# A change to a kernel

A Trainium2 kernel in raw Bass for eight cores. Each change is traced through the code before it is run; then its result is given, and at the end why.

## The inputs

The reference program's inputs, by name, type and shape, before any split over the cores:

~~~text
x: float32 [1, 96, 512, 512]
L0_conv_qkv_w: float32 [288, 96]
L0_conv_qkv_b: float32 [288]
L0_conv_dw_w: float32 [288, 1, 3, 3]
L0_conv_dw_b: float32 [288]
L0_conv_proj_w: float32 [96, 96]
L0_conv_proj_b: float32 [96]
L0_conv_temperature: float32 [6, 1, 1]
L0_conv_rel_bias_table: float32 [225, 6]
L0_ffn_W1: float32 [384, 96]
L0_ffn_b1: float32 [384]
L0_ffn_W2: float32 [96, 384]
L0_ffn_b2: float32 [96]
~~~

## The kernel

This version passes the check below. Parts that the changes do not touch are left out, as marked.

~~~python
import concourse.bass as bass
from concourse import mybir
from contextlib import ExitStack
FP32, FP16, FP8 = mybir.dt.float32, mybir.dt.float16, mybir.dt.float8e5
ALU, ACT, AX = mybir.AluOpType, mybir.ActivationFunctionType, mybir.AxisListType
CORES = 8
WS = 8
NP = WS * WS
NW = 8
PX = NW * NP
NQ = PX // 128
STEPS = (0, -1, 1)
XB = 4
CB = 2
OB = 2
def qkv_row_order(C, PC):
    rows = [range(0, C), range(2 * C, 2 * C + PC), range(C, 2 * C), range(2 * C + PC, 2 * C + 2 * PC),
            range(2 * C + 2 * PC, 3 * C)]
    return [i for r in rows for i in r]
def metaformer_block_kernel(nc, x_chan, x_pix, conv_rows, dw_taps, matrices, rel_table, out):
    N, C = x_chan.shape[0], x_chan.shape[1]
    HEADS = rel_table.shape[0]
    HD = C // HEADS
    PAIRS = HEADS // 2
    PC = 2 * HD
    KA = C + 1
    CONV = 3 * C
    WIDE = 2 * 128
    DY = 3 * CONV
    E = 128 - C
    KR = 3 * E + 6
    MT = (matrices.shape[1] - 128 - NW // 2 * PC - 7 - NP - C) // (1 + 128 + C)
    HID = MT * 128
    SIDE = 2 * WS - 1
    REL_RUN = (WS - 1) * SIDE + WS
    TILE_M = [C + PC, C + PC, PC]
    ctx = ExitStack()
    with ctx:
        ctx.enter_context(nc.allow_non_contiguous_dma(reason="small weights and the bias table"))
        def sb(name, shape, dt=FP32):
            return ctx.enter_context(nc.sbuf_tensor(name, shape, dt))
        def sem(name):
            return ctx.enter_context(nc.semaphore(name))
        mats = sb("mats", [128, matrices.shape[1]])
        at = 0
        def part(rows, cols):
            nonlocal at
            at += cols
            return mats[0:rows, at - cols:at]
# ... lines 50 to 52 left out
        edge_rows = part(128, NP)[3 * E:KR, :]
# ... lines 54 to 57 left out
        rows = sb("rows", [128, 3, C + 11])
# ... lines 59 to 86 left out
                    for n, w in (("st", 6), ("mv", 2), ("ln", 0), ("y", 0), ("ta", 0), ("tb", 0), ("r", 0),
                                 ("nb", 0), ("xn", C))} for i in (1, 2)]
        x1_pix = sb("x1_pix", [128, NQ, C])
        xa = sb("xa", [128, 2, PX], FP16)
        xb = sb("xb", [128, 2, PX], FP16)
        xr = sb("xr", [KR, 2, PX], FP16)
        q_sb = sb("q_sb", [C, 2, PX])
        k_sb = sb("k_sb", [C, 2, PX])
        v_sb = sb("v_sb", [C, XB, PX])
        qk_sq = sb("qk_sq", [C, 2, PX])
        qk_ss = sb("qk_ss", [C, 2, NW])
        qk_cl = sb("qk_cl", [C, 2, NW])
        qk_ln = sb("qk_ln", [C, 2, NW])
        qk_y = sb("qk_y", [C, 2, NW])
        qk_ta = sb("qk_ta", [C, 2, NW])
        qk_tb = sb("qk_tb", [C, 2, NW])
        qk_r = sb("qk_r", [C, 2, NW])
        qn = sb("qn", [C, 2, PX])
        kn = sb("kn", [C, PX])
# ... lines 106 to 130 left out
        conv_ps = [ctx.enter_context(nc.psum_tensor(f"conv_ps{j}", [128, PX], FP32)) for j in range(3)]
        turn_ps = ctx.enter_context(nc.psum_tensor("turn_ps", [128, 2, 512], FP32))
        wide_ps = ctx.enter_context(nc.psum_tensor("wide_ps", [128, 3, 512], FP32))
        s_rows, s_taps, s_mats, s_rel = sem("s_rows"), sem("s_taps"), sem("s_mats"), sem("s_rel")
        s_fill, s_prep, s_turned, s_wT = sem("s_fill"), sem("s_prep"), sem("s_turned"), sem("s_wT")
        s_fold, s_hi, s_lo, s_ffn = sem("s_fold"), sem("s_hi"), sem("s_lo"), sem("s_ffn")
        s_upper, s_w, s_bias, s_edge = sem("s_upper"), sem("s_w"), sem("s_bias"), sem("s_edge")
        s_shift, s_rel16 = sem("s_shift"), sem("s_rel16")
        s_middle = sem("s_middle")
        s_xc = [sem(f"s_xc{i}") for i in range(CB)]
        s_xp = [sem(f"s_xp{i}") for i in range(XB)]
        s_o = [sem(f"s_o{i}") for i in range(OB)]
        s_thirds = [sem(f"s_thirds{i}") for i in range(2)]
        s_kx = [sem(f"s_kx{i}") for i in range(2)]
        names = ("cva cvb cvc q_sb k_sb v0 v1 v2a v2s qsq ksq qss kss qkcl qkln qky qkta qktb qkr qn kn "
                 "tq tk qT kT sp p_sp z_sp rz_sp gps g_ch gm_ch gs_ch "
                 "e_ch z_ch rz_ch a_ch aT_ch vps vz ups u_sb attps att_sb yps x1 x2ps x2q hps h16 hb16 hq fps f16 "
                 "fb16 out xps1 xh_hi xh_lo xT2 xs2").split()
        names += [f"{n}{i}" for i in (1, 2) for n in ("st", "mv", "ln", "y", "ta", "tb", "r", "nb", "xn")]
        done = {n: sem("s_" + n) for n in names}
        def after(eng, name, unit, per=1):
            if 0 <= unit < N:
                eng.wait_ge(done[name], (unit + 1) * per)
        def after_latest(eng, *steps):
            for step in steps:
                if 0 <= step[1] < N:
                    return after(eng, *step)
        def live(unit):
            return 0 <= unit < N
        PARTS = [STEPS[i] + 1 for i in range(3)]
        UPPER_MOVES = 2
        MOVES = 8
        BIAS_MOVES = 3
        THIRDS = 5
        PARTED = HEADS
        def parted(eng, unit):
            if 0 <= unit < N:
                eng.wait_ge(s_kx[unit % 2], 16 * PARTED * (unit // 2 + 1))
        def grid(ap):
            return ap.rearrange("p (w r c) -> p w r c", r=WS, c=WS)
        def per_window(ap):
            return ap.rearrange("p (w n) -> p w n", n=NP)
        SLOTS = range(-5, N - 3)
        LAST_SLOTS = range(N - 3, N + 2)
        def units(t):
            return t + 5, t + 4, t + 3, t + 2, t + 1, t, t - 1
        def last_units(t):
            return *units(t)[3:], (t - 2 if t > LAST_SLOTS[0] else -1)
        FILLS = 6
        PREPS = 6
        TURNS = 6
        block = ctx.enter_context(nc.Block())
        @block.sync
        def _(sp):
            def load_pix(u):
                if live(u):
                    after(sp, "xn1", u - XB, NQ)
                    sp.dma_start(xp[:, u % XB, :, :], x_pix[u]).then_inc(s_xp[u % XB], 16)
            def load_chan(u):
                if live(u):
                    after(sp, "x1", u - CB)
                    sp.dma_start(xc[:, u % CB, :], x_chan[u]).then_inc(s_xc[u % CB], 16)
            def part_heads(n):
                after(sp, "kn", n)
                after(sp, "sp", n - 2, PAIRS)
                for h in range(HEADS):
                    rows_h = slice(h * HD, (h + 1) * HD)
                    sp.dma_start(kx[rows_h, n % 2, :, h % 2, :], per_window(kn[rows_h, :])).then_inc(s_kx[n % 2], 16)
            def move_thirds(a):
                after(sp, "xh_hi", a)
                side = a % 2
                sp.dma_start(xa[C:128, side, :], xa[E:2 * E, side, :]).then_inc(s_thirds[side], 16)
                sp.dma_start(xb[C:128, side, :], xa[0:E, side, :]).then_inc(s_thirds[side], 16)
                for dy in STEPS:
                    r0, r1 = max(0, -dy), WS - max(0, dy)
                    sp.dma_start(per_window(xr[(dy + 1) * E:(dy + 2) * E, side, :])[:, :, r0 * WS:r1 * WS],
                                 per_window(xa[2 * E:C, side, :])[:, :, (r0 + dy) * WS:(r1 + dy) * WS])\
                      .then_inc(s_thirds[side], 16)
            sp.dma_start(rows[:, :, :], conv_rows).then_inc(s_rows, 16)
            load_pix(0)
            sp.dma_start(dw_all[:, :, :].rearrange("p k o -> p (k o)"),
                         bass.AP(dw_taps.tensor, 0, [[0, KA], [1, 3 * DY]])).then_inc(s_taps, 16)
            load_pix(1)
            for half in range(2):
                for rn in range(WS):
                    p0 = half * NP + rn * WS
                    sp.dma_start(
                        rel_rows[p0:p0 + WS, :, 0:REL_RUN],
                        bass.AP(rel_table.tensor, rn * SIDE,
                                [[1, WS], [SIDE * SIDE, HEADS], [1, REL_RUN]])).then_inc(s_rel, 16)
            for u in range(2, XB):
                load_pix(u)
            sp.wait_ge(s_hi, 3)
            for dst in (conv_a, conv_b):
                sp.dma_start(dst[0:C, :, :], fold_hi[0:C, :, :]).then_inc(s_upper, 16)
            for dy in range(3):
                sp.dma_start(conv_r[3 * E + dy:3 * E + dy + 1, :], fold_hi[C:KA, dy, :]).then_inc(s_w, 16)
# ... lines 228 to 256 left out
        def _(act):
            act.dma_start(mats[:, :], matrices).then_inc(s_mats, 16)
            nc.scalar.preload_act_table_set("natural_log_exp_and_others")
            def guess(i, u):
                ln = ln_bufs[i - 1]
                after(act, f"mv{i}", u, NQ)
                nc.scalar.activation(ln["ln"][:, :], ln["mv"][:, :, 1], ACT.Ln, bias=eps_col[:, i - 1:i])\
                  .then_inc(done[f"ln{i}"], 1)
                after(act, f"ln{i}", u)
                nc.scalar.activation(ln["y"][:, :], ln["ln"][:, :], ACT.Exp, scale=-0.5).then_inc(done[f"y{i}"], 1)
            act.wait_ge(s_turned, TURNS)
            nc.scalar.activation(wT[:, :], turn_ps[0:KA, 0, 0:CONV], ACT.Copy).then_inc(s_wT, 1)
            act.wait_ge(s_fill, FILLS)
            guess(1, 0)
            for i, dy in enumerate(PARTS):
                act.wait_ge(s_fold, i + 1)
                nc.scalar.activation(fold_hi[:, dy, :], folded[:, dy, :], ACT.Copy).then_inc(s_hi, 1)
            def evacuate(u, j, dst, sq_half, name, sq_name, sum_name):
                nc.scalar.activation(dst[:, u % 2, :], conv_ps[j][0:C, :], ACT.Copy,
                                     scale=unscale[0:C, j:j + 1]).then_inc(done[name], 1)
                after(act, sum_name, u - 1)
                nc.scalar.activation(qk_sq[:, sq_half, :], conv_ps[j][0:C, :], ACT.Square,
                                     scale=unscale[0:C, j:j + 1]).then_inc(done[sq_name], 1)
            def evacuate_v(u, j):
                nc.scalar.activation(v_sb[j * PC:(j + 1) * PC, u % XB, :], conv_ps[j][C:C + PC, :], ACT.Copy,
                                     scale=unscale[C:C + PC, j:j + 1]).then_inc(done[f"v{j}"], 1)
            def spatial_exp(s, r):
                act.wait_ge(done["sp"], s * PAIRS + r + 1)
                nc.scalar.activation(p_sp[:, s % 2, r, :, :, :].rearrange("p w a n -> p (w a n)"), wide_ps[:, r, :],
                                     ACT.Exp).then_inc(done["p_sp"], 1)
            def weighted_v(m):
                after(act, "ups", m)
                nc.scalar.activation(u_sb[:, :].rearrange("p (w h n) -> p h w n", h=2, n=NP),
                                     wide_ps[0:C, 0:2, 0:PX // 2].rearrange("p h (w n) -> p h w n", n=NP),
                                     ACT.Copy).then_inc(done["u_sb"], 1)
            def guess_norms(n):
                after(act, "qkcl", n)
                nc.scalar.activation(qk_ln[:, :, :], qk_cl[:, :, :], ACT.Ln).then_inc(done["qkln"], 1)
                after(act, "qkln", n)
                nc.scalar.activation(qk_y[:, :, :], qk_ln[:, :, :], ACT.Exp, scale=-0.5)\
                  .then_inc(done["qky"], 1)
            def spatial_exps(s):
                after(act, "ups", s - 2)
                after(act, "z_sp", s - 2)
                for r in range(PAIRS):
                    spatial_exp(s, r)
            def channel_exp(s):
                after(act, "gs_ch", s)
                nc.scalar.activation(e_ch[:, :, :], gs_ch[:, :, :], ACT.Exp).then_inc(done["e_ch"], 1)
            def attended(m):
                after(act, "attps", m)
                nc.scalar.activation(att_sb[:, :], wide_ps[0:C, 1, :], ACT.Copy).then_inc(done["att_sb"], 1)
            def eight_bits(g, bank):
                after(act, "x2ps", g)
                nc.scalar.activation(x2q[:, :], conv_ps[bank][0:C, :], ACT.Copy, saturate=False)\
                  .then_inc(done["x2q"], 1)
            def hidden_sums(g):
                after(act, "hps", g)
                nc.scalar.activation(h16[:, :, :], wide_ps[:, :, :], ACT.Copy).then_inc(done["h16"], 1)
            def turned_qk(n):
                after(act, "tq", n)
                nc.scalar.activation(qT[:, :, :].rearrange("p a c -> p (a c)"), turn_ps[:, 0, 0:NQ * C],
                                     ACT.Copy).then_inc(done["qT"], 1)
                after(act, "tk", n)
                nc.scalar.activation(kT[:, :, :].rearrange("p a c -> p (a c)"), turn_ps[:, 1, 0:NQ * C],
                                     ACT.Copy).then_inc(done["kT"], 1)
            def hidden_bits(g):
                after(act, "hb16", g, MT)
                nc.scalar.activation(hq[:, :, :], hb16[:, :, :], ACT.Copy, saturate=False)\
                  .then_inc(done["hq"], 1)
            def attended_pixels(m):
                after(act, "xT2", m)
                nc.scalar.activation(x1_pix[:, :, :].rearrange("p j c -> p (j c)"), conv_ps[2][:, 0:NQ * C],
                                     ACT.Copy).then_inc(done["xs2"], 1)
            def network_sums(g, bank):
                after(act, "fps", g)
                after(act, "fb16", g - 1)
                nc.scalar.activation(f16[:, :], bank[0:C, :], ACT.Copy).then_inc(done["f16"], 1)
            for t in SLOTS:
                b, a, c, n, s, m, g = units(t)
                if live(n):
                    after(act, "cvb", n)
                    evacuate(n, 1, k_sb, 1, "k_sb", "ksq", "kss")
                    evacuate_v(n, 1)
                if live(c):
                    after(act, "cvc", c)
                    nc.scalar.activation(v_sb[2 * PC:C, c % XB, :], conv_ps[2][PC:2 * PC, :],
                                         ACT.Copy, scale=unscale[PC:2 * PC, 2:3]).then_inc(done["v2a"], 1)
                if live(m):
                    weighted_v(m)
                if live(n):
                    guess_norms(n)
                if live(s):
                    spatial_exps(s)
                if live(s):
                    channel_exp(s)
# ... lines 353 to 415 left out
        def _(dve):
            dve.wait_ge(s_rows, 16)
            for i, cols in enumerate((slice(0, KA), slice(C + 2, C + 11), slice(C + 1, C + 2))):
                last = nc.vector.tensor_reduce(row_max[:, :, i], rows[:, :, cols], AX.X, ALU.max,
                                               apply_absolute_value=True)
            last.then_inc(s_prep, 1)
            dve.wait_ge(s_prep, 1)
            nc.vector.tensor_tensor(row_scale[:, :], row_max[:, :, 0], row_max[:, :, 1], ALU.mult)\
# ... lines 424 to 435 left out
            last = nc.vector.tensor_tensor(b_scaled[:, :, C], rows[:, :, C + 1], row_inv[:, :], ALU.mult)
            last.then_inc(s_prep, 1)
            nc.vector.tensor_scalar(unscale[0:C, 0:1], row_scale[0:C, 0:1], float(HD) ** -0.5, None, ALU.mult)
            nc.vector.tensor_copy(unscale[C:128, 0:1], row_scale[C:128, 0:1])
            nc.vector.tensor_copy(unscale[:, 1:2], row_scale[:, 1:2])
            for p0 in range(0, 3 * PC, PC):
                nc.vector.tensor_copy(unscale[p0:p0 + PC, 2:3], row_scale[0:PC, 2:3])
            def statistics(i, u, src):
                ln = ln_bufs[i - 1]
                for j in range(NQ):
                    nc.vector.bn_stats(ln["st"][:, j, :], src(j)).then_inc(done[f"st{i}"], 1)
                after(dve, f"st{i}", u, NQ)
                for j in range(NQ):
                    nc.vector.bn_aggr(ln["mv"][:, j, :], ln["st"][:, j, :]).then_inc(done[f"mv{i}"], 1)
            def refine(i, u, step):
                ln, eps = ln_bufs[i - 1], (1e-6, 1e-5)[i - 1]
                if step == 0:
                    after(dve, f"y{i}", u)
                    nc.vector.scalar_tensor_tensor(ln["ta"][:, :], ln["y"][:, :], -0.5, ln["y"][:, :],
                                                   ALU.mult, ALU.mult).then_inc(done[f"ta{i}"], 1)
                if step == 1:
                    after(dve, f"ta{i}", u)
                    nc.vector.scalar_tensor_tensor(ln["tb"][:, :], ln["mv"][:, :, 1], eps, ln["ta"][:, :],
                                                   ALU.add, ALU.mult).then_inc(done[f"tb{i}"], 1)
                if step == 2:
                    after(dve, f"tb{i}", u)
                    after(dve, f"xn{i}", u - 1, NQ)
                    nc.vector.scalar_tensor_tensor(ln["r"][:, :], ln["tb"][:, :], 1.5, ln["y"][:, :],
                                                   ALU.add, ALU.mult).then_inc(done[f"r{i}"], 1)
                if step == 3:
                    after(dve, f"r{i}", u)
                    nc.vector.scalar_tensor_tensor(ln["nb"][:, :], ln["mv"][:, :, 0], -1.0, ln["r"][:, :],
                                                   ALU.mult, ALU.mult).then_inc(done[f"nb{i}"], 1)
            def sum_squares(n, half, sq_name, name):
                after(dve, sq_name, n)
                nc.vector.tensor_reduce(qk_ss[:, half, :], per_window(qk_sq[:, half, :]), AX.X, ALU.add)\
                  .then_inc(done[name], 1)
            def refine_all(u):
                for step in range(4):
                    refine(2, u, step)
            def refine_norms(u, step):
                if step == 0:
                    after(dve, "qky", u)
                    nc.vector.scalar_tensor_tensor(qk_ta[:, :, :], qk_y[:, :, :], -0.5, qk_y[:, :, :],
                                                   ALU.mult, ALU.mult).then_inc(done["qkta"], 1)
                if step == 1:
                    after(dve, "qkta", u)
                    nc.vector.tensor_tensor(qk_tb[:, :, :], qk_ta[:, :, :], qk_cl[:, :, :], ALU.mult)\
                      .then_inc(done["qktb"], 1)
                if step == 2:
                    after(dve, "qktb", u)
                    nc.vector.scalar_tensor_tensor(qk_r[:, :, :], qk_tb[:, :, :], 1.5, qk_y[:, :, :],
                                                   ALU.add, ALU.mult).then_inc(done["qkr"], 1)
            def unit_norm(n, j, dst, src, name):
                nc.vector.tensor_tensor(per_window(dst), per_window(src[:, n % 2, :]),
                                        qk_r[:, j, :].unsqueeze(2).to_broadcast([C, NW, NP]),
                                        ALU.mult).then_inc(done[name], 1)
            def fold(i, dy):
                def tiles(ap):
                    return ((ap[:, 0:3 * WIDE], 0, WIDE), (ap[:, 3 * WIDE:DY], WIDE, CONV))
                for (dst, o0, o1), (taps, _, _) in zip(tiles(folded[:, dy, :]), tiles(dw_all[:, dy, :])):
# ... lines 497 to 500 left out
                if i == 0:
                    last.then_inc(s_middle, 1)
                    dve.wait_ge(s_middle, 1)
                    for dst, o0, o1 in tiles(folded[:, dy, :]):
                        centre = dst[:, o1 - o0:2 * (o1 - o0)]
                        last = nc.vector.tensor_tensor(centre, centre, turn_ps[0:KA, 1, o0:o1], ALU.add)
                last.then_inc(s_fold, 1)
            def lower_half(i, dy):
                dve.wait_ge(s_hi, i + 1)
                nc.vector.tensor_tensor(fold_lo[:, dy, :], folded[:, dy, :], fold_hi[:, dy, :], ALU.subtract)\
                  .then_inc(s_lo, 1)
            def setup_between(b, s):
                if b == 0:
                    dve.wait_ge(s_wT, 1)
                    dve.wait_ge(s_taps, 16)
                    for i, dy in enumerate(PARTS):
                        fold(i, dy)
                        if i < 2:
                            refine(1, 0, 2 * i)
                            refine(1, 0, 2 * i + 1)
                    for i, dy in enumerate(PARTS):
                        lower_half(i, dy)
                    dve.wait_ge(s_mats, 16)
                    nc.vector.tensor_copy(xr[3 * E:KR, :, :].rearrange("p b (w n) -> p (b w) n", n=NP),
                                          edge_rows.unsqueeze(1).to_broadcast([KR - 3 * E, 2 * NW, NP]))\
                      .then_inc(s_edge, 1)
                if b == 1:
                    dve.wait_ge(s_rel, 16 * 2 * WS)
                    nc.vector.tensor_reduce(rel_max[:, :], rel_bias, AX.XY, ALU.max).then_inc(s_shift, 2)
                    dve.wait_ge(s_shift, 2)
                    for h in range(HEADS):
                        last = nc.vector.tensor_scalar(
                            rel_shift[:, h, :].rearrange("p (a b) -> p a b", b=WS), rel_bias[:, h, :, :],
                            rel_max[:, h:h + 1], None, ALU.subtract)
                    last.then_inc(s_shift, 1)
                    dve.wait_ge(s_shift, 3)
                    for half in range(2):
# ... lines 538 to 545 left out
                    nc.vector.tensor_copy(w1T[:, :], w1_f, saturate=False)
                    nc.vector.tensor_copy(w2T[:, :], w2_f, saturate=False).then_inc(s_ffn, 1)
                    dve.wait_ge(s_ffn, 2)
                    nc.vector.tensor_copy(b1_f[:, :], b1_q[:, :])
                    nc.vector.tensor_copy(b2_f[:, :], b2_q[:, :]).then_inc(s_ffn, 1)
                if s == 0:
                    dve.wait_ge(s_ffn, 3)
                    dve.wait_ge(s_fill, FILLS)
            def last_of_v(c, i):
                v2 = v_sb[2 * PC:C, c % XB, :].rearrange("p (k c) -> p k c", c=WS)
                p0, dst, src = ((0, slice(1, WS), slice(0, WS - 1)), (2 * PC, slice(0, WS - 1), slice(1, WS)))[i]
                if i == 0:
                    after(dve, "v2a", c)
                else:
                    dve.wait_ge(done["v2s"], c * 2 + 1)
                nc.vector.scalar_tensor_tensor(
                    v2[:, :, dst], conv_ps[2][p0:p0 + PC, :].rearrange("p (k c) -> p k c", c=WS)[:, :, src],
                    unscale[p0:p0 + PC, 2:3], v2[:, :, dst], ALU.mult, ALU.add).then_inc(done["v2s"], 1)
            def clamp_squares(n):
                after(dve, "kss", n)
                nc.vector.tensor_scalar(qk_cl[:, :, :], qk_ss[:, :, :], 1e-24, None, ALU.max)\
                  .then_inc(done["qkcl"], 1)
            def scale_scores(s):
                after(dve, "gps", s)
                nc.vector.scalar_tensor_tensor(
                    g_ch[:, :, :].rearrange("p (h w) c -> p h (w c)", h=2), turn_ps[0:C, :, 0:NW // 2 * PC],
                    temp_col, head_mask.unsqueeze(1).to_broadcast([C, 2, NW // 2 * PC]),
                    ALU.mult, ALU.add).then_inc(done["g_ch"], 1)
            def channel_max(s):
                after(dve, "g_ch", s)
                nc.vector.tensor_reduce(gm_ch[:, :], g_ch[:, :, :], AX.X, ALU.max).then_inc(done["gm_ch"], 1)
            def norm_q(n):
                after(dve, "sp", n - 2, PAIRS)
                after(dve, "tq", n - 2)
                after(dve, "qkr", n)
                unit_norm(n, 0, qn[:, n % 2, :], q_sb, "qn")
            def norm_k(n):
                after(dve, "tk", n - 1)
                parted(dve, n - 1)
                unit_norm(n, 1, kn[:, :], k_sb, "kn")
            def shift_scores(s):
                after(dve, "gm_ch", s)
                nc.vector.tensor_tensor(gs_ch[:, :, :], g_ch[:, :, :],
                                        gm_ch[:, :].unsqueeze(2).to_broadcast([C, NW, PC]),
                                        ALU.subtract).then_inc(done["gs_ch"], 1)
            def channel_sums(s):
                after(dve, "e_ch", s)
                nc.vector.tensor_reduce(z_ch[:, :], e_ch[:, :, :], AX.X, ALU.add).then_inc(done["z_ch"], 1)
            def channel_inverse(s):
                after(dve, "z_ch", s)
                nc.vector.reciprocal(rz_ch[:, :], z_ch[:, :]).then_inc(done["rz_ch"], 1)
            def channel_weights(s):
                after(dve, "rz_ch", s)
                nc.vector.tensor_tensor(a_ch[:, :, :], e_ch[:, :, :],
                                        rz_ch[:, :].unsqueeze(2).to_broadcast([C, NW, PC]),
                                        ALU.mult).then_inc(done["a_ch"], 1)
            def add_input(m):
                after(dve, "yps", m)
                dve.wait_ge(s_xc[m % CB], 16 * (m // CB + 1))
                after(dve, "out", m - 2)
                nc.vector.scalar_tensor_tensor(x1[:, m % 2, :], conv_ps[2][0:C, :], proj_bias,
                                               xc[:, m % CB, :], ALU.add, ALU.add).then_inc(done["x1"], 1)
            def hidden_bias(g):
                after(dve, "h16", g)
                for j in range(MT):
                    nc.vector.tensor_scalar(hb16[:, j, :], h16[:, j, :], b1_f[:, j:j + 1], 0.0,
                                            ALU.add, ALU.max).then_inc(done["hb16"], 1)
            def spatial_sums(s):
                after(dve, "p_sp", s, PAIRS)
                nc.vector.tensor_reduce(z_sp[:, :, :, :].rearrange("p r w a -> p (r w a)"),
                                        p_sp[:, s % 2, :, :, :, :].rearrange("p r w a n -> p (r w a) n"), AX.X, ALU.add)\
                  .then_inc(done["z_sp"], 1)
            def turn_weights(s):
                after(dve, "a_ch", s)
                nc.vector.transpose(aT_ch[:, s % 2, :, :].rearrange("p w c -> p (w c)"),
                                    a_ch[:, :, :].rearrange("p w d -> p (w d)")).then_inc(done["aT_ch"], 1)
            def spatial_inverse(s):
                after(dve, "z_sp", s)
                nc.vector.reciprocal(rz_sp[:, :, :, :], z_sp[:, :, :, :]).then_inc(done["rz_sp"], 1)
            def statistics_2(m):
                after(dve, "xs2", m)
                statistics(2, m, lambda j: x1_pix[:, j, :])
            def divide_v(s):
                after(dve, "rz_sp", s)
                after(dve, "vps", s)
                turned = turn_ps[:, 0, 0:NQ * C].rearrange("p (w r a d) -> p w r a d", r=PAIRS, a=2, d=HD)
                for par in range(2):
                    nc.vector.tensor_tensor(
                        vz[:, :, par, :].rearrange("p w (r a d) -> p w r a d", a=2, d=HD)[:, :, :, par, :],
                        turned[:, :, :, par, :],
                        rz_sp[:, :, :, par].rearrange("p r w -> p w r").unsqueeze(3)
                        .to_broadcast([128, NW // 2, PAIRS, HD]), ALU.mult).then_inc(done["vz"], 1)
            def network_bias(g):
                after(dve, "f16", g)
                after(dve, "out", g - 1)
                nc.vector.tensor_scalar(fb16[:, :], f16[:, :], b2_f[:, 0:1], None, ALU.add)\
                  .then_inc(done["fb16"], 1)
            for t in SLOTS:
# ... lines 644 to 672 left out
                if live(b):
                    dve.wait_ge(s_xp[b % XB], 16 * (b // XB + 1))
                    statistics(1, b, lambda j: xp[:, b % XB, j, :])
                if live(s):
# ... lines 677 to 742 left out
        def _(pool):
            fills = ((b_scaled[:, :, :], 0.0), (eps_col[:, 0:1], 1e-6), (eps_col[:, 1:2], 1e-5),
                     (xr[0:3 * E, :, :], 0.0), (kx[:, :, :, :, :], 0.0), (vz[:, :, :, :], 0.0))
            for i, (dst, value) in enumerate(fills):
                nc.gpsimd.memset(dst, value).then_inc(s_fill, 1)
                pool.wait_ge(s_fill, i + 1)
            def normalise(i, u, src):
                ln = ln_bufs[i - 1]
                after(pool, f"nb{i}", u)
                for j in range(NQ):
                    nc.gpsimd.tensor_scalar(ln["xn"][:, j, :], src(j), ln["r"][:, j:j + 1], ln["nb"][:, j:j + 1],
                                            ALU.mult, ALU.add).then_inc(done[f"xn{i}"], 1)
            def add_residual(g):
                after(pool, "fb16", g)
                if g >= OB:
                    pool.wait_ge(s_o[g % OB], 16 * (g // OB))
                nc.gpsimd.tensor_tensor(o_sb[:, g % OB, :], x1[:, g % 2, :], fb16[:, :], ALU.add)\
                  .then_inc(done["out"], 1)
            for t in SLOTS:
                b, a, c, n, s, m, g = units(t)
                if live(g):
                    normalise(2, g, lambda j: x1_pix[:, j, :])
                if live(a):
                    after(pool, "xps1", a - 1)
                    normalise(1, a, lambda j: xp[:, a % XB, j, :])
                if live(g):
                    add_residual(g)
            for t in LAST_SLOTS:
                n, s, m, g, f = last_units(t)
                if live(n):
                    normalise(2, g, lambda j: x1_pix[:, j, :])
                if live(f):
                    add_residual(f)
                if live(m):
                    after(pool, "x2ps", g)
                    normalise(2, m, lambda j: x1_pix[:, j, :])
        @block.tensor
        def _(pe):
            mm = nc.tensor.matmul
            pe.wait_ge(s_mats, 16)
            pe.wait_ge(s_prep, PREPS)
            for i, src in enumerate((w_scaled, b_scaled)):
                for j, rows_j in enumerate(TILE_M):
                    o0 = j * TILE_M[0]
                    nc.tensor.transpose(turn_ps[0:KA, i, o0:o0 + rows_j], src[0:rows_j, j, :],
                                        ident[0:rows_j, 0:rows_j]).then_inc(s_turned, 1)
            def conv(c, j, first, last):
                def cols(dx):
                    return slice((dx + 1) * WIDE + j * 128, (dx + 1) * WIDE + (j + 1) * 128)
                for k in range(first, last + 1):
                    dy, dx = (STEPS[k // 3], STEPS[k % 3]) if k < 9 else (0, STEPS[k - 9])
                    r0, r1, c0, c1 = max(0, -dy), WS - max(0, dy), max(0, -dx), WS - max(0, dx)
                    dst = grid(conv_ps[j][:, :])[:, :, r0:r1, c0:c1]
                    def shifted(x):
                        return grid(x[:, c % 2, :])[:, :, r0 + dy:r1 + dy, c0 + dx:c1 + dx]
                    if k < 9:
                        mm(dst, conv_a[:, dy + 1, cols(dx)], shifted(xa), start=(k == 0), stop=False)
                        mm(dst, conv_b[:, dy + 1, cols(dx)], shifted(xb), start=False, stop=False)
                    else:
                        step = mm(dst, conv_r[:, cols(dx)], shifted(xr), start=False, stop=(k == 11))
                if last == 11:
                    step.then_inc(done[("cva", "cvb")[j]], 1)
            def conv2(c):
                last_tile = slice(3 * WIDE, DY)
                for dy in STEPS:
                    r0, r1 = max(0, -dy), WS - max(0, dy)
                    dst = per_window(conv_ps[2][0:3 * PC, :])[:, :, r0 * WS:r1 * WS]
                    for w, x in ((conv_a, xa), (conv_b, xb)):
                        mm(dst, w[:, dy + 1, last_tile],
                           per_window(x[:, c % 2, :])[:, :, (r0 + dy) * WS:(r1 + dy) * WS],
                           start=(dy == 0 and x is xa), stop=False)
                mm(conv_ps[2][0:3 * PC, :], conv_r[:, last_tile], xr[:, c % 2, :], start=False, stop=True)\
                  .then_inc(done["cvc"], 1)
            def to_pixels(dst, src):
                for j in range(NQ):
                    last = nc.tensor.transpose(dst[:, j * C:(j + 1) * C], src[:, j * 128:(j + 1) * 128],
                                               ident[0:C, 0:C])
                return last
            def to_channels(dst, src):
                for j in range(NQ):
                    last = nc.tensor.transpose(dst[:, j * 128:(j + 1) * 128], src[:, j, :], ident)
                return last
            def scores(s):
                for w in range(NW):
                    half, col = w % 2 * NP, w // 2 * 2 * NP
                    for r in range(PAIRS):
                        ch = slice(r * PC, (r + 1) * PC)
                        last = mm(wide_ps[half:half + NP, r, col:col + 2 * NP], qn[ch, s % 2, w * NP:(w + 1) * NP],
                                  kx[ch, s % 2, w, :, :].rearrange("p a n -> p (a n)"),
                                  start=False, stop=(w >= NW - 2))
                        if w == NW - 1:
                            last.then_inc(done["sp"], 1)
            def biases(s):
                if s == 0:
                    pe.wait_ge(s_rel16, 1)
                for r in range(PAIRS):
                    mm(wide_ps[:, r, :].rearrange("p (w n) -> p w n", n=2 * NP),
                       fold16[:, :, :].rearrange("p h n -> p (h n)"),
                       rel_both[:, 2 * r:2 * r + 2, :].rearrange("p a n -> p (a n)").unsqueeze(1)
                       .to_broadcast([128, NW // 2, 2 * NP]), start=True, stop=False)
            def weigh_v(m):
                after(pe, "vz", m, 2)
                after_latest(pe, ("h16", m - 2), ("p_sp", m, PAIRS))
                for w in range(NW // 2):
                    for par in range(2):
                        for r in range(PAIRS):
                            for h in range(2):
                                px = slice(h * NP, (h + 1) * NP)
                                last = mm(wide_ps[r * PC:(r + 1) * PC, h, w * NP:(w + 1) * NP],
                                          vz[px, w, par, r * PC:(r + 1) * PC], p_sp[px, m % 2, r, w, par, :],
                                          start=(par == 0), stop=(par == 1))
                last.then_inc(done["ups"], 1)
            def channel_scores(s):
                after_latest(pe, ("v0", s + 1), ("kT", s))
                for i in range(NW // 2):
                    for h in range(2):
                        p = slice(h * NP, (h + 1) * NP)
                        for r in range(PAIRS):
                            ch = slice(r * PC, (r + 1) * PC)
                            last = mm(turn_ps[ch, h, i * PC:(i + 1) * PC], qT[p, i, ch], kT[p, i, ch],
                                      start=True, stop=True)
                last.then_inc(done["gps"], 1)
            def spatial_scores(s):
                after(pe, "u_sb", s - 1)
                biases(s)
                parted(pe, s)
                after(pe, "qn", s)
                scores(s)
            def weigh_channels(m):
                after_latest(pe, ("p_sp", m + 1, PAIRS), ("u_sb", m))
                for w in range(NW):
                    for r in range(PAIRS):
                        ch = slice(r * PC, (r + 1) * PC)
                        last = mm(wide_ps[ch, 1, w * NP:(w + 1) * NP],
                                  aT_ch[ch, m % 2, w % 2 * (NW // 2) + w // 2, :],
                                  u_sb[ch, w * NP:(w + 1) * NP], start=True, stop=True)
                last.then_inc(done["attps"], 1)
            def turn_normalised(g, bank):
                if not live(g + 5):
                    after(pe, "xn2", g, NQ)
                after(pe, "v2s", g + 4, 2)
                if bank == 1:
                    after(pe, "v1", g + 3)
                to_channels(conv_ps[bank][0:C, :], ln_bufs[1]["xn"]).then_inc(done["x2ps"], 1)
            def hidden_layer(g):
                after(pe, "x2q", g)
                if g == 0:
                    pe.wait_ge(s_ffn, 2)
                for j in range(MT):
                    last = mm(wide_ps[:, j, :], w1T[:, j * 128:(j + 1) * 128], x2q[:, :], start=True, stop=True)
                last.then_inc(done["hps"], 1)
            def project(m):
                if not live(m - 1) or not live(m + 3):
                    after(pe, "att_sb", m)
                    after(pe, "v2s", m + 3, 2)
                mm(conv_ps[2][0:C, :], projT, att_sb[:, :], start=True, stop=True).then_inc(done["yps"], 1)
            def turn_qk(n):
                after(pe, "kn", n)
                to_pixels(turn_ps[:, 0, :], qn[:, n % 2, :]).then_inc(done["tq"], 1)
                to_pixels(turn_ps[:, 1, :], kn).then_inc(done["tk"], 1)
            def turn_attended(m):
                after(pe, "x1", m)
                to_pixels(conv_ps[2], x1[:, m % 2, :]).then_inc(done["xT2"], 1)
            def output_layer(g, bank):
                after(pe, "hq", g)
                for j in range(MT):
                    last = mm(bank[0:C, :], w2T[:, j * C:(j + 1) * C], hq[:, j, :],
                              start=(j == 0), stop=(j == MT - 1))
                last.then_inc(done["fps"], 1)
            def turn_v(s):
                after(pe, "kT", s + 1)
                if not live(s + 1):
                    after(pe, "g_ch", s)
                after(pe, "v2s", s, 2)
                after(pe, "v1", s)
                to_pixels(turn_ps[:, 0, :], v_sb[:, s % XB, :]).then_inc(done["vps"], 1)
            for t in SLOTS:
                b, a, c, n, s, m, g = units(t)
                if live(c):
                    if c == 0:
                        pe.wait_ge(s_edge, 1)
                        pe.wait_ge(s_upper, 16 * UPPER_MOVES)
                        pe.wait_ge(s_w, 16 * MOVES)
                        pe.wait_ge(s_bias, 16 * BIAS_MOVES)
                        after(pe, "xh_lo", c)
                    pe.wait_ge(s_thirds[c % 2], 16 * THIRDS * (c // 2 + 1))
                    after(pe, "xs2", g)
                    conv2(c)
# ... lines 931 to 942 left out
                if live(a):
                    after(pe, "xn1", a, NQ)
                    after(pe, "v1", n)
                    to_channels(conv_ps[1][0:C, :], ln_bufs[0]["xn"]).then_inc(done["xps1"], 1)
                if live(m):
                    weigh_channels(m)
# ... lines 949 to 995 left out
def kernel(x, L0_conv_qkv_w, L0_conv_qkv_b, L0_conv_dw_w, L0_conv_dw_b, L0_conv_proj_w, L0_conv_proj_b,
           L0_conv_temperature, L0_conv_rel_bias_table, L0_ffn_W1, L0_ffn_b1, L0_ffn_W2, L0_ffn_b2):
    import numpy as np
    from concourse.bass_utils import run_bass_kernel_spmd
    x = np.asarray(x)
    _, C, H, Wd = x.shape
    heads = L0_conv_temperature.shape[0]
    hd = C // heads
    pc, hid = 2 * hd, L0_ffn_W1.shape[0]
    mt = hid // 128
    strips = x[0].reshape(C, CORES, H // CORES // WS, WS, Wd // WS // NW, NW, WS)
    strips = strips.transpose(1, 2, 4, 0, 5, 3, 6).reshape(CORES, -1, C, PX)
    by_pixel = strips.reshape(CORES, -1, C, NQ, 128).transpose(0, 1, 4, 3, 2)
    order = qkv_row_order(C, pc)
    by_row = np.concatenate([np.asarray(L0_conv_qkv_w), np.asarray(L0_conv_qkv_b)[:, None],
                             np.asarray(L0_conv_dw_b)[:, None], np.asarray(L0_conv_dw_w).reshape(3 * C, 9)], 1)[order]
    by_row = np.concatenate([by_row, np.zeros((3 * 128 - 3 * C, C + 11), np.float32)])
    conv_rows = np.ascontiguousarray(by_row.reshape(3, 128, C + 11).transpose(1, 0, 2))
    taps = np.asarray(L0_conv_dw_w).reshape(3 * C, 9)[order].T.reshape(3, 3, 3 * C)
    dw_taps = np.concatenate([taps[:, :, :256].reshape(3, -1), taps[:, :, 256:].reshape(3, -1)], 1)
    above = np.arange(NP) >= WS
    inside = np.stack([above, above | True, above[::-1]] * 2)
    edge_rows = np.zeros((128, NP), np.float32)
# ... lines 1019 to 1040 left out
    args = [nc.dram_tensor(n, a.shape, mybir.dt.from_np(a.dtype), kind="ExternalInput").ap()
            for n, a in per_core[0].items()]
    args.append(nc.dram_tensor("out_0", per_core[0]["x_chan"].shape, FP32, kind="ExternalOutput").ap())
# ... lines 1044 to 1049 left out
~~~

## The check

Each version is built for the chip and then run in the instruction-level simulator with its race detector on. The run must end, and the outputs must be finite and agree with the reference within bounds. A version can fail by a data race, a semaphore race, a deadlock, NaN or inf, wrong values, a read of memory that it has not written, or a refusal by the build. The simulator fills memory that was never written with NaN and refuses most reads of bytes that still belong to an earlier tile.

## Change 1, to the kernel above

~~~diff
--- before.py
+++ after.py
@@ -93,6 +93,7 @@
         q_sb = sb("q_sb", [C, 2, PX])
         k_sb = sb("k_sb", [C, 2, PX])
         v_sb = sb("v_sb", [C, XB, PX])
+        v_win = sb("v_win", [C, PX])
         qk_sq = sb("qk_sq", [C, 2, PX])
         qk_ss = sb("qk_ss", [C, 2, NW])
         qk_cl = sb("qk_cl", [C, 2, NW])
@@ -142,7 +143,7 @@
         s_o = [sem(f"s_o{i}") for i in range(OB)]
         s_thirds = [sem(f"s_thirds{i}") for i in range(2)]
         s_kx = [sem(f"s_kx{i}") for i in range(2)]
-        names = ("cva cvb cvc q_sb k_sb v0 v1 v2a v2s qsq ksq qss kss qkcl qkln qky qkta qktb qkr qn kn "
+        names = ("cva cvb cvc q_sb k_sb v0 v1 v2a v2s v_win qsq ksq qss kss qkcl qkln qky qkta qktb qkr qn kn "
                  "tq tk qT kT sp p_sp z_sp rz_sp gps g_ch gm_ch gs_ch "
                  "e_ch z_ch rz_ch a_ch aT_ch vps vz ups u_sb attps att_sb yps x1 x2ps x2q hps h16 hb16 hq fps f16 "
                  "fb16 out xps1 xh_hi xh_lo xT2 xs2").split()
@@ -166,8 +167,11 @@
         def parted(eng, unit):
             if 0 <= unit < N:
                 eng.wait_ge(s_kx[unit % 2], 16 * PARTED * (unit // 2 + 1))
-        def grid(ap):
-            return ap.rearrange("p (w r c) -> p w r c", r=WS, c=WS)
+        ROW = WS * NW
+        def by_place(ap):
+            return ap.rearrange("p (n w) -> p n w", w=NW)
+        def placed(ap):
+            return ap.rearrange("p (w n) -> p n w", n=NP)
         def per_window(ap):
             return ap.rearrange("p (w n) -> p w n", n=NP)
         SLOTS = range(-5, N - 3)
@@ -203,9 +207,8 @@
                 sp.dma_start(xb[C:128, side, :], xa[0:E, side, :]).then_inc(s_thirds[side], 16)
                 for dy in STEPS:
                     r0, r1 = max(0, -dy), WS - max(0, dy)
-                    sp.dma_start(per_window(xr[(dy + 1) * E:(dy + 2) * E, side, :])[:, :, r0 * WS:r1 * WS],
-                                 per_window(xa[2 * E:C, side, :])[:, :, (r0 + dy) * WS:(r1 + dy) * WS])\
-                      .then_inc(s_thirds[side], 16)
+                    sp.dma_start(xr[(dy + 1) * E:(dy + 2) * E, side, r0 * ROW:r1 * ROW],
+                                 xa[2 * E:C, side, (r0 + dy) * ROW:(r1 + dy) * ROW]).then_inc(s_thirds[side], 16)
             sp.dma_start(rows[:, :, :], conv_rows).then_inc(s_rows, 16)
             load_pix(0)
             sp.dma_start(dw_all[:, :, :].rearrange("p k o -> p (k o)"),
@@ -272,10 +275,10 @@
                 act.wait_ge(s_fold, i + 1)
                 nc.scalar.activation(fold_hi[:, dy, :], folded[:, dy, :], ACT.Copy).then_inc(s_hi, 1)
             def evacuate(u, j, dst, sq_half, name, sq_name, sum_name):
-                nc.scalar.activation(dst[:, u % 2, :], conv_ps[j][0:C, :], ACT.Copy,
+                nc.scalar.activation(placed(dst[:, u % 2, :]), by_place(conv_ps[j][0:C, :]), ACT.Copy,
                                      scale=unscale[0:C, j:j + 1]).then_inc(done[name], 1)
                 after(act, sum_name, u - 1)
-                nc.scalar.activation(qk_sq[:, sq_half, :], conv_ps[j][0:C, :], ACT.Square,
+                nc.scalar.activation(placed(qk_sq[:, sq_half, :]), by_place(conv_ps[j][0:C, :]), ACT.Square,
                                      scale=unscale[0:C, j:j + 1]).then_inc(done[sq_name], 1)
             def evacuate_v(u, j):
                 nc.scalar.activation(v_sb[j * PC:(j + 1) * PC, u % XB, :], conv_ps[j][C:C + PC, :], ACT.Copy,
@@ -521,9 +524,10 @@
                     for i, dy in enumerate(PARTS):
                         lower_half(i, dy)
                     dve.wait_ge(s_mats, 16)
-                    nc.vector.tensor_copy(xr[3 * E:KR, :, :].rearrange("p b (w n) -> p (b w) n", n=NP),
-                                          edge_rows.unsqueeze(1).to_broadcast([KR - 3 * E, 2 * NW, NP]))\
-                      .then_inc(s_edge, 1)
+                    for side in range(2):
+                        last = nc.vector.tensor_copy(by_place(xr[3 * E:KR, side, :]),
+                                                     edge_rows.unsqueeze(2).to_broadcast([KR - 3 * E, NP, NW]))
+                    last.then_inc(s_edge, 1)
                 if b == 1:
                     dve.wait_ge(s_rel, 16 * 2 * WS)
                     nc.vector.tensor_reduce(rel_max[:, :], rel_bias, AX.XY, ALU.max).then_inc(s_shift, 2)
@@ -552,14 +556,15 @@
                     dve.wait_ge(s_ffn, 3)
                     dve.wait_ge(s_fill, FILLS)
             def last_of_v(c, i):
-                v2 = v_sb[2 * PC:C, c % XB, :].rearrange("p (k c) -> p k c", c=WS)
-                p0, dst, src = ((0, slice(1, WS), slice(0, WS - 1)), (2 * PC, slice(0, WS - 1), slice(1, WS)))[i]
+                v2 = v_sb[2 * PC:C, c % XB, :].rearrange("p (r m) -> p r m", m=ROW)
+                left, right = slice(0, ROW - NW), slice(NW, ROW)
+                p0, dst, src = ((0, right, left), (2 * PC, left, right))[i]
                 if i == 0:
                     after(dve, "v2a", c)
                 else:
                     dve.wait_ge(done["v2s"], c * 2 + 1)
                 nc.vector.scalar_tensor_tensor(
-                    v2[:, :, dst], conv_ps[2][p0:p0 + PC, :].rearrange("p (k c) -> p k c", c=WS)[:, :, src],
+                    v2[:, :, dst], conv_ps[2][p0:p0 + PC, :].rearrange("p (r m) -> p r m", m=ROW)[:, :, src],
                     unscale[p0:p0 + PC, 2:3], v2[:, :, dst], ALU.mult, ALU.add).then_inc(done["v2s"], 1)
             def clamp_squares(n):
                 after(dve, "kss", n)
@@ -752,6 +757,13 @@
                 for j in range(NQ):
                     nc.gpsimd.tensor_scalar(ln["xn"][:, j, :], src(j), ln["r"][:, j:j + 1], ln["nb"][:, j:j + 1],
                                             ALU.mult, ALU.add).then_inc(done[f"xn{i}"], 1)
+            def order_v(s):
+                after(pool, "v2s", s, 2)
+                after(pool, "v0", s)
+                after(pool, "v1", s)
+                after(pool, "vps", s - 1)
+                nc.gpsimd.tensor_scalar(placed(v_win[:, :]), by_place(v_sb[:, s % XB, :]),
+                                        1.0, 0.0, ALU.mult, ALU.add).then_inc(done["v_win"], 1)
             def add_residual(g):
                 after(pool, "fb16", g)
                 if g >= OB:
@@ -765,12 +777,16 @@
                 if live(a):
                     after(pool, "xps1", a - 1)
                     normalise(1, a, lambda j: xp[:, a % XB, j, :])
+                if live(s):
+                    order_v(s)
                 if live(g):
                     add_residual(g)
             for t in LAST_SLOTS:
                 n, s, m, g, f = last_units(t)
                 if live(n):
                     normalise(2, g, lambda j: x1_pix[:, j, :])
+                if live(s):
+                    order_v(s)
                 if live(f):
                     add_residual(f)
                 if live(m):
@@ -792,9 +808,12 @@
                 for k in range(first, last + 1):
                     dy, dx = (STEPS[k // 3], STEPS[k % 3]) if k < 9 else (0, STEPS[k - 9])
                     r0, r1, c0, c1 = max(0, -dy), WS - max(0, dy), max(0, -dx), WS - max(0, dx)
-                    dst = grid(conv_ps[j][:, :])[:, :, r0:r1, c0:c1]
+                    def grid(ap, dr, dc):
+                        rows = ap.rearrange("p (r m) -> p r m", m=ROW)
+                        return rows[:, r0 + dr:r1 + dr, (c0 + dc) * NW:(c1 + dc) * NW]
+                    dst = grid(conv_ps[j][:, :], 0, 0)
                     def shifted(x):
-                        return grid(x[:, c % 2, :])[:, :, r0 + dy:r1 + dy, c0 + dx:c1 + dx]
+                        return grid(x[:, c % 2, :], dy, dx)
                     if k < 9:
                         mm(dst, conv_a[:, dy + 1, cols(dx)], shifted(xa), start=(k == 0), stop=False)
                         mm(dst, conv_b[:, dy + 1, cols(dx)], shifted(xb), start=False, stop=False)
@@ -806,10 +825,9 @@
                 last_tile = slice(3 * WIDE, DY)
                 for dy in STEPS:
                     r0, r1 = max(0, -dy), WS - max(0, dy)
-                    dst = per_window(conv_ps[2][0:3 * PC, :])[:, :, r0 * WS:r1 * WS]
+                    dst = conv_ps[2][0:3 * PC, r0 * ROW:r1 * ROW]
                     for w, x in ((conv_a, xa), (conv_b, xb)):
-                        mm(dst, w[:, dy + 1, last_tile],
-                           per_window(x[:, c % 2, :])[:, :, (r0 + dy) * WS:(r1 + dy) * WS],
+                        mm(dst, w[:, dy + 1, last_tile], x[:, c % 2, (r0 + dy) * ROW:(r1 + dy) * ROW],
                            start=(dy == 0 and x is xa), stop=False)
                 mm(conv_ps[2][0:3 * PC, :], conv_r[:, last_tile], xr[:, c % 2, :], start=False, stop=True)\
                   .then_inc(done["cvc"], 1)
@@ -913,9 +931,8 @@
                 after(pe, "kT", s + 1)
                 if not live(s + 1):
                     after(pe, "g_ch", s)
-                after(pe, "v2s", s, 2)
-                after(pe, "v1", s)
-                to_pixels(turn_ps[:, 0, :], v_sb[:, s % XB, :]).then_inc(done["vps"], 1)
+                after(pe, "v_win", s)
+                to_pixels(turn_ps[:, 0, :], v_win).then_inc(done["vps"], 1)
             for t in SLOTS:
                 b, a, c, n, s, m, g = units(t)
                 if live(c):
@@ -1005,7 +1022,9 @@
     mt = hid // 128
     strips = x[0].reshape(C, CORES, H // CORES // WS, WS, Wd // WS // NW, NW, WS)
     strips = strips.transpose(1, 2, 4, 0, 5, 3, 6).reshape(CORES, -1, C, PX)
-    by_pixel = strips.reshape(CORES, -1, C, NQ, 128).transpose(0, 1, 4, 3, 2)
+    by_place = x[0].reshape(C, CORES, H // CORES // WS, WS, Wd // WS // NW, NW, WS)
+    by_place = by_place.transpose(1, 2, 4, 0, 3, 6, 5).reshape(CORES, -1, C, NQ, 128)
+    by_pixel = by_place.transpose(0, 1, 4, 3, 2)
     order = qkv_row_order(C, pc)
     by_row = np.concatenate([np.asarray(L0_conv_qkv_w), np.asarray(L0_conv_qkv_b)[:, None],
                              np.asarray(L0_conv_dw_b)[:, None], np.asarray(L0_conv_dw_w).reshape(3 * C, 9)], 1)[order]
~~~

### Trace

1. Inventory of the hunks, in order.
   - `v_win` is a new `[C, PX]` FP32 buffer, 2048 bytes per partition, and `done["v_win"]` is a new semaphore.
   - The global `grid` goes. `ROW = 64`, `by_place` and `placed` come.
   - `move_thirds` fills `xr` from `xa` by flat ranges.
   - `evacuate` reads `conv_ps[j]` through `by_place` and writes `q_sb`/`k_sb`/`qk_sq` through `placed`.
   - The edge-row copy becomes two DVE copies with one increment of `s_edge`.
   - `last_of_v` shifts by `NW` within rows of 64.
   - Pool gains `order_v` in both loops.
   - `conv` and `conv2` use rows of 64.
   - `turn_v` waits on `v_win` and reads `v_win`.
   - On the host, `by_pixel` is built from `by_place`; `strips` stays.

2. Host order. The reshaped axes are C, core, strip row, r, strip column, w, c. `transpose(1, 2, 4, 0, 3, 6, 5)` yields core, strip row, strip column, C, r, c, w. The pixel index is therefore r*64 + c*8 + w. The split into `NQ` by 128 and `transpose(0, 1, 4, 3, 2)` give `[128, NQ, C]` per unit, the same shape as before. Unit numbering equals that of `strips`, so `x_chan[u]` and `x_pix[u]` cover the same pixels in different orders. The printed readers of `xp` are the LayerNorm 1 statistics and `normalise(1, ...)`, both per pixel. The residual uses `xc`, which stays in window order.

3. Are the two views in `evacuate` of equal shape? `by_place` is `"p (n w) -> p n w"` with w=8, giving [C, 64, 8] with steps 8, 1. `placed` is `"p (w n) -> p n w"` with n=64, giving [C, 64, 8] with steps 1, 64. Element (n, w) goes from n*8+w to w*64+n. For n=9, w=3, column 75 goes to 201, which is window 3, place 9. Each destination column is written once. ACT may read PSUM and write SBUF in FP32. `sum_squares` and `unit_norm` with `per_window` then see window order.

4. Convolution slices. Take k with dy=-1, dx=1: r0=1, r1=8, c0=0, c1=7. The destination is rows 1:8, columns 0:56, and the source is rows 0:7, columns 8:64. Column m = c*8+w, so +8 moves c by one and keeps w; windows do not mix. k=0 is dy=0, dx=0 and covers all 512 columns with `start=True`. By the Trainium skill's page on PSUM, that matmul clears and then sets the written bits of the bank, so later partial rectangles accumulate. Each output is one 2 KiB bank. The inner `grid` is called in the same trip that binds r0 to c1, so the closure is current. For k 9 to 11, dy=0 and `xr` shifts by dx only.

5. `conv2` has dy=0 over 0:512 first with start. Then dy=-1 has destination 64:512 and source 0:448, and dy=1 has destination 0:448 and source 64:512. Widths match. `x is xa` is true only for the first weight pair.

6. Border of `xr`. For dy=-1 the DMA writes 64:512 from `xa` 0:448; columns 0:64 are row r=0. Who writes those? Pool's fill `(xr[0:3 * E, :, :], 0.0)` does, on both sides, and no printed DMA touches them again. For dy=1, 448:512 stays zero by the same fill. There are three moves of 16 plus two more, which equals `THIRDS = 5`. Sources and destinations keep their partitions in dim 0.

7. Edge rows. `edge_rows.unsqueeze(2)` broadcast to [KR-3E, 64, 8] matches `by_place(xr[3 * E:KR, side, :])`. Column n*8+w gets place n, which is right. Does one increment on the second copy cover the first? The Trainium skill's page on PSUM states that the VectorE queue is strict FIFO, and the increment fires on completion of the later copy. The halves are disjoint, neither copy reads the other, and `pe.wait_ge(s_edge, 1)` is satisfied by 1.

8. `last_of_v`. dx=-1 sits at p0=0: destination 8:64, source 0:56. dx=+1 sits at p0=2*PC: destination 0:56, source 8:64. Both are [PC, 8, 56]. `v2a` writes the centre into `v_sb` by flat place order, and `evacuate_v` does so too, so all three parts of `v_sb` agree. The second addition still waits for `v2s` at 2c+1.

9. `order_v` legality. Pool reads and writes only SBUF, with immediates 1.0 and 0.0, and both views are [C, 64, 8] in FP32. The `placed` destination has an inner step of 256 bytes, which costs time only. All C rows of `v_sb[:, s % XB, :]` must be written: `v0` and `v1` cover the first 2*PC and `v2s` at 2(s+1) covers the last PC after `v2a`. All three are awaited. First trip: s=0 at t=-1, where `after(pool, "vps", -1)` issues no wait; values required are v2s 2, v0 1, v1 1. Nothing is read unwritten.

10. Overwrites. Does `order_v(s)` write `v_win` while PE reads it? It waits for vps ≥ s, which is incremented by the last transpose of unit s-1, and matmuls complete in order. Does ACT overwrite `v_sb[s % 4]` while Pool reads? The first ACT writer for unit s+4 is `v2a`, which waits for `cvc` of s+4. `conv2(s+4)` is at slot s+1, since c=t+3, while unit s is slot s-1. If `turn_v(s)` runs in its own slot, PE has waited on `v_win` s+1 by then, and the read is finished. The calls of `turn_v` are in left-out lines; its `kT` of s+1 and DVE's `divide_v(s)` feeding `weigh_v(m)` fit that slot. `v1` and `v0` for s+4 come later still.

11. Waits removed from `turn_v`: `v2s` s and `v1` s. Pool has waited for both before incrementing `v_win`, so PE inherits them. `v_win` has one incrementer and one count per unit, so no other increment can meet that wait.

12. Can Pool stall before `order_v(s)`? In slot t it first needs `nb2` of g=s-2, then `xps1` of a-1 and `nb1` of a. `xps1` of a-1 is a PE act of the previous slot. `setup_between` refines unit 0 of LayerNorm 1 while b=0, so `nb1` of unit 0 belongs to the previous slot. In a steady slot PE itself waits for `xn1` of a before its `xps1`, which already forces both normalisations. `add_residual(g)` comes after `order_v(s)`, so `fb16` of this slot cannot block it. Middle trip t=2: order is xn2 of 1, xn1 of 6, v_win of 3, out of 1. The DVE order of `refine_all` against `divide_v` is left out.

13. Tail. At t=N-4, s=N-3 runs in the main loop. At t=N-3 Pool does xn2 of N-4, v_win of N-2, then waits for x2ps of N-4 and makes xn2 of N-3. At t=N-2 it makes v_win of N-1, then out of N-4. The order for N-1 stands behind x2ps of N-4 and nb2 of N-3, both work of slot N-3. At t=N-1, s=N and nothing runs. The total is N increments for N waits. A cycle would arise if PE put `turn_v(N-1)` ahead of slot N-3's own work, and no printed line does so.

14. Left-out users. Lines 353 to 415 write `xa` from `conv_ps[1]`; a flat copy carries place order unchanged. A remaining use of the old `grid` cannot be seen. The SBUF total cannot be formed; growth is 2 KiB. Listed semaphores remain below the 256 on the core, of which some are reserved.

15. Weighing. The layout is consistent from host to `turn_v`, and no printed line yields a fault. The riskiest new access is Pool's read of `v_sb` and write of `v_win`, closed by `after(pool, "vps", s - 1)` and by `after(pe, "v_win", s)` ahead of later convolutions. The remaining doubt is a cycle through the unseen DVE and PE order. The forecast is a pass.

Verdict before the run: it passes the check (chance of passing: 84 in 100).

### Result

The version passed the check.

## Why change 1 passed

A near version failed with a data race:

~~~text
RaceCondition: Serialization hazard (Pool instruction with Q7 core 4 reading SBUF partitions 64-79 then Pool instruction with Q7 core 0 reading SBUF partitions 64-79): the earlier instruction is Pool instruction #18 and engine Pool is only synchronized with Pool instructions through #14 when the current instruction issues; two Q7 cores both reading, or both writing, the same 16 SBUF partitions at the same time can corrupt data and hang the Pool engine (seen on trn2 hardware). Make the Pool engine wait for the earlier instruction's completion before it issues the current one.
Earlier instruction:
[cut]
~~~

From that version to this one (the hunks that bear on the fault; 7 others are left out):

~~~diff
--- before.py
+++ after.py
@@ -760,8 +758,11 @@
                     nc.gpsimd.tensor_scalar(ln["xn"][:, j, :], src(j), ln["r"][:, j:j + 1], ln["nb"][:, j:j + 1],
                                             ALU.mult, ALU.add).then_inc(done[f"xn{i}"], 1)
-            def last_of_v(c):
-                after(pool, "v2s", c, 2)
-                nc.gpsimd.tensor_scalar(placed(v_sb[2 * PC:C, c % XB, :]), by_place(v_placed[2 * PC:C, :]),
-                                        1.0, 0.0, ALU.mult, ALU.add).then_inc(done["v2"], 1)
+            def order_v(s):
+                after(pool, "v2s", s, 2)
+                after(pool, "v0", s)
+                after(pool, "v1", s)
+                after(pool, "vps", s - 1)
+                nc.gpsimd.tensor_scalar(placed(v_win[:, :]), by_place(v_sb[:, s % XB, :]),
+                                        1.0, 0.0, ALU.mult, ALU.add).then_inc(done["v_win"], 1)
             def add_residual(g):
                 after(pool, "fb16", g)
@@ -777,6 +778,6 @@
                     after(pool, "xps1", a - 1)
                     normalise(1, a, lambda j: xp[:, a % XB, j, :])
-                if live(c):
-                    last_of_v(c)
+                if live(s):
+                    order_v(s)
                 if live(g):
                     add_residual(g)
~~~

The place most likely to break was Pool's own instruction sequence. `order_v` now sits directly behind `normalise(1, ...)`, with no wait between them that names the normalisation's completion. What keeps it right is the operand pair `placed(v_win[:, :])` and `by_place(v_sb[:, s % XB, :])`: both start at partition 0. The printed memsets, `normalise` and `add_residual` start at 0 as well, so each Q7 core meets the same 16 partitions in every Pool instruction.

The near version used `v_placed[2 * PC:C, :]` and `v_sb[2 * PC:C, c % XB, :]`. The message has core 0 reading partitions 64-79, so the operand starts at 64, which is `2 * PC`. An instruction starting at 0 gives those partitions to core 4. Core 4's instruction is #18, likely the last of the `normalise` loop, and Pool was synchronized only through #14. `after(pool, "v2s", c, 2)` waits for DVE. Through the convolution of unit c it can cover Pool's normalisation of unit c, but not `normalise(1, ...)` of unit c + 1, which Pool issues just before `last_of_v(c)`.

The deciding rule comes from the message: two cores reading the same 16 partitions need the earlier instruction's completion known to Pool before the current one issues, by a wait or an explicit drain. The GPSIMD page supports it only in part: consecutive Pool instructions are no barrier between cores.

Copying all C rows also needs `v0` and `v1`, and reusing the single buffer `v_win` needs `vps` of `s - 1`; `order_v` waits for each.

On a chip. No chip run of this version is shown, and a pass in the simulator leaves that open.

The trace in hindsight. The forecast was right, but the deciding risk was not tested. Step 9 calls the Pool instruction legal from memory and dtype and never compares start partitions with its Pool neighbours. Step 15 closes the riskiest access with `after(pool, "vps", s - 1)`, which protects `v_win` but not one core from another.

Step 13 is false in "At t=N-1, s=N and nothing runs": `order_v` does not run, but f=N-3 gives `add_residual(N-3)` and m=N-1 gives `normalise(2, N-1)`.

Step 10 guessed where `turn_v` is called. Step 12 leaves the `nb1` timing beyond unit 0 open; step 13's freedom from a cycle and step 14 lean on left-out lines. The pass settles the doubts about SBUF space and a surviving use of the old `grid`, and the one about a cycle in the simulator only.

To carry over. When a change adds a Pool instruction on a partition slice, compare its operands' start partitions with those of the Pool instructions before and after it.
